# A change to a kernel

A Trainium2 kernel in Tile for eight cores. Each change is traced through the code before it is run; then its result is given, and at the end why.

## The inputs

The reference program's inputs, by name, type and shape, before any split over the cores:

~~~text
L0_attn_a_x: bfloat16 [2, 2048, 256]
L0_attn_a_w_qkv: bfloat16 [256, 768]
L0_attn_a_w_out: bfloat16 [256, 256]
L0_attn_a_pos_bias: bfloat16 [44, 16]
L0_attn_a_scale_embed: bfloat16 [44, 16]
L0_attn_a_if_gain: bfloat16 [16]
L0_attn_b_Wqkv: bfloat16 [256, 768]
L0_attn_b_Wo: bfloat16 [256, 256]
L0_ffn_W1: bfloat16 [8, 1024, 256]
L0_ffn_b1: bfloat16 [8, 1024]
L0_ffn_W2: bfloat16 [8, 256, 1024]
L0_ffn_b2: bfloat16 [8, 256]
~~~

## The kernel

This version passes the check below.

~~~python
import numpy as np
import ml_dtypes
import concourse.bass as bass
from concourse import mybir
BF = mybir.dt.bfloat16
F32 = mybir.dt.float32
AF = mybir.ActivationFunctionType
ALU = mybir.AluOpType
GROUP = [list(range(8))]
DIAG = [128, 96, 384]
EPS = 1e-5
LO, HI = 1e-26, 1e26
def input_shard_spec():
    w = ("core_a", "core_b", "hbm")
    return {
        "L0_ffn_W1": (w, None, None),
        "L0_ffn_b1": (w, None),
        "L0_ffn_W2": (w, None, None),
        "L0_ffn_b2": (w, None),
    }
def _consts():
    p = np.arange(128)
    c = {}
    c["ident"] = np.eye(128)
    e = np.arange(16)
    c["hmask"] = np.concatenate([p[:, None] // 16 + 8 * ct == e[None, :] for ct in range(2)], 1).astype(float)
    c["pmask"] = ((p[:, None] // 16) % 2 == np.arange(2)[None, :]).astype(float)
    gs = np.zeros((128, 128))
    gm = np.zeros((128, 2))
    for h in range(16):
        gs[h, p // 16 == h % 8] = 1.0
        gm[h, h // 8] = 1.0
    c["gsel"] = gs
    c["gmask"] = gm
    return c
BANKS = [[0, 1, 2], [3, 4, 10], [5, 6, 7], [8, 9]]
def _rope():
    inv = 1.0 / 10000.0 ** (np.arange(0, 16, 2, dtype=np.float32) / 16)
    fr = np.outer(np.arange(2048, dtype=np.float32), inv)
    emb = np.concatenate([fr, fr], -1)
    e = np.arange(128) % 16
    tab = np.stack([np.cos(emb).T[e], np.sin(emb).T[e]], 1)
    return tab.reshape(128, 2, 4, 512).transpose(2, 0, 1, 3)
def kernel(tc, ins, outs):
    nc = tc.nc
    bf = ml_dtypes.bfloat16
    cdict = _consts()
    offs, n = {}, 0
    for k, v in cdict.items():
        offs[k] = (n, n + v.shape[1])
        n += v.shape[1]
    cb_dram = nc.inline_tensor(np.concatenate(list(cdict.values()), 1).astype(bf), name="cbf")
    rope_dram = nc.inline_tensor(_rope().astype(bf), name="crope")
    indc = np.zeros((11, 4, 3))
    for b, gs in enumerate(BANKS):
        for u, g in enumerate(gs):
            indc[g, b, u] = 1.0
    ind_dram = nc.inline_tensor(indc.astype(bf), name="cind")
    fl = np.ones((8, 128, 2), np.float32)
    for r in (0, 4):
        fl[r, :, 0] = 0.0
        fl[r, :96, 1] = 0.0
    flag_dram = nc.inline_tensor(fl, name="cflag")
    deltas = list(range(41)) + DIAG
    tt = np.arange(512).reshape(4, 128).T
    neg_dram = nc.inline_tensor(np.where(tt[:, :, None] < np.array(deltas), -1e30, 0.0).astype(np.float32), name="cneg")
    x_d = ins["L0_attn_a_x"].rearrange("b t c -> (b t) c")
    out_d = outs[0].rearrange("b t c -> (b t) c")
    pid = nc.sync.partition_id()
    pidv = nc.vector.partition_id()
    with tc.sbuf_pool(name="per", bufs=1) as per, tc.sbuf_pool(name="wk", bufs=2) as wk, \
            tc.psum_pool(name="psm", bufs=1) as psm, \
            tc.tile_pool(name="dr", bufs=1, space=bass.MemoryType.DRAM) as dr:
        cnt = [0]
        state = {"mm": [6, 7, 0, 1], "i": 0}
        def bank(b, shape, dt=F32):
            cnt[0] += 1
            return psm.tile(shape, dt, name=f"ps{cnt[0]}", offset=2048 * b)
        def mm(shape, dt=F32):
            l = state["mm"]
            state["i"] += 1
            return bank(l[state["i"] % len(l)], shape, dt)
        def AP(t, dims):
            return bass.AP(tensor=t.tensor, offset=t.offset, ap=[list(t.ap[0])] + dims)
        xb = per.tile([128, 7, 256], BF, name="xb")
        hs = nc.s_assert_within((pid * 512 + 3712) & 4095, 0, 3712,
                                skip_runtime_bounds_check_because="a multiple of 512 plus 128, modulo 4096, is at most 3712")
        nc.sync.dma_start(out=xb[:, 0:3, :], in_=x_d[bass.ds(hs, 384), :].rearrange("(n p) c -> p n c", p=128))
        x_own = x_d[bass.ds(pid * 512, 512), :].rearrange("(n p) c -> p n c", p=128)
        nc.sync.dma_start(out=xb[:, 3:4, :], in_=x_own[:, 0:1, :])
        nc.sync.dma_start(out=xb[:, 4:7, :], in_=x_own[:, 1:4, :])
        flg = per.tile([128, 2], F32, name="flg")
        nc.sync.dma_start(out=flg[:], in_=flag_dram[bass.ds(pid, 1), :, :].rearrange("o p c -> (o p) c"))
        cb = per.tile([128, n], BF, name="cb")
        nc.scalar.dma_start(out=cb[:], in_=cb_dram[:, :])
        wa = per.tile([128, 2, 768], BF, name="wa")
        nc.scalar.dma_start(out=wa[:], in_=ins["L0_attn_a_w_qkv"].rearrange("(k p) n -> p k n", p=128))
        sem_in = per.tile([44, 16], BF, name="sem_in")
        nc.scalar.dma_start(out=sem_in[:], in_=ins["L0_attn_a_scale_embed"][:, :])
        warm = per.tile([1, 1], F32, name="warm")
        nc.vector.memset(warm[:], 0.0)
        nc.scalar.activation(warm[:], warm[:], AF.Exp)
        pbx = per.tile([11, 4, 32], BF, name="pbx")
        nc.vector.memset(pbx[:], 0.0)
        pb_d = ins["L0_attn_a_pos_bias"]
        for par in range(2):
            nc.sync.dma_start(out=pbx[5 * par:5 * par + 5, :, 0:16], in_=pb_d[0:40, :].rearrange("(g j u) h -> u g j h", g=5, u=2)[par])
        nc.sync.dma_start(out=pbx[10:11, :, 0:16], in_=pb_d[40:44, :].rearrange("(o j) h -> o j h", o=1))
        ind = per.tile([11, 4, 3], BF, name="ind")
        nc.sync.dma_start(out=ind[:], in_=ind_dram[:, :, :])
        gain = per.tile([16, 1], BF, name="gain")
        nc.sync.dma_start(out=gain[:], in_=ins["L0_attn_a_if_gain"].rearrange("(a b) -> a b", b=1))
        z = wk.tile([128, 2688], BF, name="Ph", bufs=3)
        nc.gpsimd.memset(z[:], 0.0)
        Dm = [dr.tile([128, 2688], BF, name=f"Dm{i}") for i in range(4)]
        Dh = dr.tile([40, 1280], BF, name="Dh")
        nc.sync.dma_start(out=Dh[:, :], in_=z[0:40, 0:1280])
        nc.sync.dma_start(out=Dm[0][:, :], in_=z[:])
        w12 = wk.tile([128, 2, 2048], BF, name="every")
        w1 = w12[:, 0, :].rearrange("p (a b) -> p a b", a=8)
        w2 = w12[:, 1, :].rearrange("p (a b) -> p a b", a=2)
        nc.sync.dma_start(out=w1, in_=ins["L0_ffn_W1"].rearrange("g (k p) n -> p (g k) n", p=128))
        nc.sync.dma_start(out=w2, in_=ins["L0_ffn_W2"].rearrange("g (k p) n -> p (g k) n", p=128))
        wo_raw = per.tile([128, 2, 256], BF, name="wo_raw")
        nc.sync.dma_start(out=wo_raw[:], in_=ins["L0_attn_a_w_out"].rearrange("(k p) n -> p k n", p=128))
        b1n = per.tile([8, 128], BF, name="b1n")
        nc.sync.dma_start(out=b1n[:], in_=ins["L0_ffn_b1"].rearrange("g (k p) -> (g k) p", p=128))
        b2 = per.tile([1, 256], BF, name="b2")
        nc.sync.dma_start(out=b2[:], in_=ins["L0_ffn_b2"][:, :])
        wbq = per.tile([128, 2, 768], BF, name="wbq")
        nc.sync.dma_start(out=wbq[:], in_=ins["L0_attn_b_Wqkv"].rearrange("(k p) n -> p k n", p=128))
        tabs = per.tile([128, 2, 512], BF, name="tabs")
        nc.sync.dma_start(out=tabs[:], in_=rope_dram[bass.ds(pid & 3, 1), :, :, :].rearrange("o p s t -> (o p) s t"))
        wob = per.tile([128, 2, 256], BF, name="wob")
        nc.sync.dma_start(out=wob[:], in_=ins["L0_attn_b_Wo"].rearrange("(k p) n -> p k n", p=128))
        for i in range(1, 4):
            nc.sync.dma_start(out=Dm[i][:, :], in_=z[:])
        def C(k):
            return cb[:, offs[k][0]:offs[k][1]]
        ident = C("ident")
        nhalf = per.tile([128, 8], F32, name="nhalf")
        nc.vector.memset(nhalf[:], -0.5)
        ones1 = per.tile([1, 168], BF, name="ones1")
        nc.vector.memset(ones1[:], 1.0)
        zrow = per.tile([1, 272], BF, name="zrow")
        nc.vector.memset(zrow[:], 0.0)
        onec = per.tile([128, 1], BF, name="onec")
        nc.vector.memset(onec[:], 1.0)
        kT = per.tile([128, 2, 896], BF, name="kT")
        qe = per.tile([128, 2, 600], BF, name="qe")
        qo = per.tile([128, 2, 600], BF, name="qo")
        for t_ in (qe, qo):
            nc.vector.memset(t_[:, :, 0:40], 0.0)
            nc.vector.memset(t_[:, :, 548:600], 0.0)
        VB = [per.tile([128, 4, 16, 17], BF, name=f"VB{c}") for c in range(4)]
        V = per.tile([128, 12, 16, 17], BF, name="V")
        nc.gpsimd.memset(V[:, :, :, 16:17], 1.0)
        for c in range(4):
            nc.gpsimd.memset(VB[c][:, :, :, 16:17], 1.0)
        pmf = per.tile([128, 2], F32, name="pmf")
        nc.gpsimd.tensor_copy(pmf[:], C("pmask"))
        recs = per.tile([128, 8, 16], F32, name="recs")
        okt = per.tile([128, 8, 16], BF, name="okt")
        x1 = per.tile([128, 4, 256], F32, name="x1")
        x2 = per.tile([128, 4, 256], F32, name="x2")
        M = per.tile([128, 2, 256], BF, name="M")
        bM = per.tile([1, 256], BF, name="bM")
        woa = per.tile([128, 2, 256], BF, name="woa")
        def ln_stats(xs, nb, nm):
            st = wk.tile([128, nb, 6], F32, name="st" + nm)
            mv = wk.tile([128, nb, 2], F32, name="mv" + nm)
            for b in range(nb):
                nc.vector.bn_stats(st[:, b, :], xs(b))
            for b in range(nb):
                nc.vector.bn_aggr(mv[:, b, :], st[:, b, :])
            ve = wk.tile([128, nb], F32, name="ve" + nm)
            nc.vector.tensor_scalar(ve[:], mv[:, :, 1], EPS, None, op0=ALU.add)
            return mv, ve
        def rstd(ve, nb, nm):
            rs = wk.tile([128, nb], F32, name="rs" + nm)
            nc.gpsimd.tensor_tensor(rs[:], ve[:], nhalf[:, 0:nb], op=ALU.pow)
            return rs
        def copy(act, dst, src):
            (nc.scalar.copy if act else nc.vector.tensor_copy)(dst, src)
        xT = per.tile([128, 2, 896], BF, name="xT")
        lnA = {}
        def stats_a(bl, nm):
            mv, ve = ln_stats(lambda b: xb[:, bl[b], :], len(bl), nm)
            rs = rstd(ve, len(bl), nm)
            for i, b in enumerate(bl):
                lnA[b] = (mv[:, i, 0:1], rs[:, i:i + 1])
        def norm_a(bl):
            tps = []
            for b, act in bl:
                xn = wk.tile([128, 256], BF, name="xna", bufs=4)
                nc.vector.tensor_scalar(xn[:], xb[:, b, :], *lnA[b], op0=ALU.subtract, op1=ALU.mult)
                tp = mm([128, 2, 128], BF)
                for k in range(2):
                    nc.tensor.transpose(tp[:, k, :], xn[:, 128 * k:128 * k + 128], ident)
                if act:
                    nc.scalar.copy(xT[:, :, 128 * b:128 * b + 128], tp[:])
                else:
                    tps.append((b, tp))
            for b, tp in tps:
                nc.vector.tensor_copy(xT[:, :, 128 * b:128 * b + 128], tp[:])
        def qproj(ct, a, b):
            ps = mm([128, 512])
            for k in range(2):
                nc.tensor.matmul(ps[:, 0:b - a], lhsT=wa[:, k, 128 * ct:128 * ct + 128], rhs=xT[:, k, 384 + a:384 + b], start=(k == 0), stop=(k == 1))
            copy(a > 0, qe[:, ct, 40 + a:40 + b], ps[:, 0:b - a])
            return lambda: nc.scalar.copy(qo[:, ct, 39 + a:39 + b], ps[:, 0:b - a])
        def kproj(ct, a, b, parts):
            ps = mm([128, 512])
            for k in range(2):
                nc.tensor.matmul(ps[:, 0:b - a], lhsT=wa[:, k, 256 + 128 * ct:384 + 128 * ct], rhs=xT[:, k, a:b], start=(k == 0), stop=(k == 1))
            return [lambda u=u, v=v: nc.scalar.copy(kT[:, ct, u:v], ps[:, u - a:v - a]) for (u, v) in parts]
        def vproj(b):
            a, nt = (128 * b, 128) if b < 7 else ((384 - 96 + 128 * (b - 7), 128) if b < 11 else (344, 40))
            ps = mm([128, 256])
            for k in range(2):
                nc.tensor.matmul(ps[0:nt, :], lhsT=xT[:, k, a:a + nt], rhs=wa[:, k, 512:768], start=(k == 0), stop=(k == 1))
            src = ps[0:nt, :].rearrange("p (h d) -> p h d", d=16)
            if b in (0, 1, 2, 7, 11):
                f = 1 if b == 7 else 0
                nc.scalar.activation(V[0:nt, b, :, 0:16], src, AF.Copy, scale=flg[0:nt, f:f + 1])
            else:
                nc.scalar.copy(V[0:nt, b, :, 0:16], src)
        wse = per.tile([128, 2, 44, 16], BF, name="wse")
        def prep_wse():
            sprep = per.tile([44, 8, 16], BF, name="sprep")
            nc.gpsimd.tensor_copy(sprep[:], AP(sem_in[:], [[0, 8], [1, 16]]))
            seps = mm([128, 64])
            nc.tensor.matmul(seps[:, 0:44], lhsT=sprep[:].rearrange("p a b -> p (a b)"), rhs=ident[0:44, 0:44], start=True, stop=True)
            sew = per.tile([128, 44], F32, name="sew")
            def scale():
                nc.vector.tensor_scalar(sew[:], seps[:, 0:44], 1.0, 0.25, op0=ALU.add, op1=ALU.mult)
            def rest():
                for ct in range(2):
                    nc.gpsimd.tensor_tensor(wse[:, ct], AP(C("hmask")[:, 16 * ct:16 * ct + 16], [[0, 44], [1, 16]]), AP(sew[:], [[1, 44], [0, 16]]), op=ALU.mult)
                for b in (0, 1, 2, 7, 11):
                    f = 1 if b == 7 else 0
                    nc.gpsimd.tensor_scalar(V[:, b, :, 16], V[:, b, :, 16], flg[:, f:f + 1], None, op0=ALU.mult)
            return scale, rest
        def prep_ffn():
            w2T = wk.tile([128, 8, 256], BF, name="w2T", bufs=1)
            for o8 in range(8):
                tp = mm([128, 2, 128], BF)
                for k in range(2):
                    nc.tensor.transpose(tp[:, k, :], w2[:, k, 128 * o8:128 * o8 + 128], ident)
                nc.scalar.copy(w2T[:, o8, :].rearrange("p (a b) -> p a b", a=2), tp[:])
            b1p = mm([128, 8], BF)
            nc.tensor.transpose(b1p[:], b1n[:], ident[0:8, 0:8])
            b1T = per.tile([128, 8], BF, name="b1T")
            nc.scalar.copy(b1T[:], b1p[:])
            yield
            for k in range(2):
                ps = mm([128, 256])
                for o8 in range(8):
                    nc.tensor.matmul(ps[:], lhsT=w1[:, o8, 128 * k:128 * k + 128], rhs=w2T[:, o8, :], start=(o8 == 0), stop=(o8 == 7))
                nc.scalar.copy(M[:, k, :], ps[:])
                yield
            ps = mm([1, 256])
            for o8 in range(8):
                nc.tensor.matmul(ps[:], lhsT=b1T[:, o8:o8 + 1], rhs=w2T[:, o8, :], start=(o8 == 0), stop=False)
                if o8 == 3:
                    yield
            nc.tensor.matmul(ps[:], lhsT=ident[0:1, 0:1], rhs=b2[:], start=False, stop=True)
            nc.scalar.copy(bM[:], ps[:])
        def prep_woa():
            gps = mm([128, 2])
            nc.tensor.matmul(gps[:], lhsT=C("gsel")[0:16, :], rhs=grhs[:], start=True, stop=True)
            gv = per.tile([128, 2], F32, name="gv")
            nc.scalar.copy(gv[:], gps[:])
            for k in range(2):
                nc.scalar.activation(woa[:, k, :], wo_raw[:, k, :], AF.Copy, scale=gv[:, k:k + 1])
        bMb = per.tile([128, 256], F32, name="bMb")
        def prep_bmb():
            ps = mm([128, 256])
            nc.tensor.matmul(ps[:], lhsT=ones1[:, 0:128], rhs=bM[:], start=True, stop=True)
            nc.scalar.copy(bMb[:], ps[:])
        wrot = per.tile([128, 2, 2, 16, 16], BF, name="wrot")
        grhs = per.tile([16, 2], BF, name="grhs")
        def prep_gain():
            gf = per.tile([16, 1], F32, name="gf")
            nc.gpsimd.tensor_copy(gf[:], gain[:])
            nc.gpsimd.tensor_scalar(grhs[:], C("gmask")[0:16, :], gf[:, 0:1], None, op0=ALU.mult)
        def prep_wrot():
            for k in range(2):
                src = wbq[:, k, 0:512].rearrange("p (w h d) -> p w h d", d=16, w=2)
                nc.gpsimd.tensor_scalar(wrot[:, k, :, :, 0:8], src[:, :, :, 8:16], -1.0, None, op0=ALU.mult)
                nc.gpsimd.tensor_copy(wrot[:, k, :, :, 8:16], src[:, :, :, 0:8])
        Phs, prods, pts = {}, {}, {}
        Phh = per.tile([40, 80, 16], BF, name="Phh")
        def products(i, ct, fine=False):
            n0 = 168 if i == 0 else 128
            s_lo = -40 if i == 0 else 128 * i
            d = n0 - 128
            prod = wk.tile([128, 44, 168], BF, name="prod", bufs=3)
            prods[i, ct] = prod
            kd = kT[:, ct, 384 + 128 * i - 128:384 + 128 * i]
            qd = qe[:, ct, 40 + 128 * i:168 + 128 * i]
            if d:
                nc.gpsimd.memset(prod[:, 41:44, 0:d], 0.0)
            nc.gpsimd.tensor_tensor(prod[:, 41:43, d:n0], AP(qd, [[0, 2], [1, 128]]), AP(kd, [[32, 2], [1, 128]]), op=ALU.mult)
            nc.gpsimd.tensor_tensor(prod[:, 43, d:n0], qd, kT[:, ct, 128 * i:128 + 128 * i], op=ALU.mult)
            for par in range(2):
                ns = 21 - par
                qs = (qe, qo)[par][:, ct, s_lo + 40:s_lo + 40 + n0]
                kk = kT[:, ct, 384 + s_lo:384 + s_lo + n0]
                pieces = [(nc.vector, 0, 8), (nc.vector, 8, ns)]
                if ct == 1 and par == 1:
                    pieces = [(nc.gpsimd, 16, 20), (nc.vector, 0, 8), (nc.vector, 8, 16)]
                if fine:
                    pieces = [(e, j, min(j + 4, b_)) for (e, a_, b_) in pieces for j in range(a_, b_, 4)]
                for (eng, j0, j1) in pieces:
                    eng.tensor_tensor(prod[:, par + 2 * j0:par + 2 * j1 - 1:2, 0:n0],
                                      bass.AP(tensor=qs.tensor, offset=qs.offset + 2 * j0, ap=[list(qs.ap[0]), [2, j1 - j0], [1, n0]]),
                                      AP(kk, [[0, j1 - j0], [1, n0]]), op=ALU.mult)
                    if eng is nc.vector:
                        yield
        SLOTS = [[8 * g + 2 * j for j in range(4)] for g in range(5)] + [[8 * g + 2 * j + 1 for j in range(4)] for g in range(5)] + [[40, 41, 42, 43]]
        scs, pTs = {}, {}
        def scores(i, ct):
            n0 = 168 if i == 0 else 128
            if ct == 0:
                scs[i] = [bank(2 + b, [128, 3, 168]) for b in range(4)]
                pTs[i] = wk.tile([128, 11, 168], BF, name="pT", bufs=1)
                for b in range(4):
                    nc.tensor.matmul(scs[i][b][:].rearrange("p a b -> p (a b)"), lhsT=pbx[:].rearrange("g a b -> g (a b)"), rhs=AP(ind[:, b, :], [[1, 3], [0, 168]]), start=True, stop=False, skip_group_check=True)
            for b, gs in enumerate(BANKS):
                for u, g in enumerate(gs):
                    for j, sl in enumerate(SLOTS[g]):
                        nc.tensor.matmul(scs[i][b][32 * j:32 * j + 16, u, 0:n0], lhsT=wse[:, ct, sl, :], rhs=prods[i, ct][:, sl, 0:n0],
                                         start=False, stop=(ct == 1), skip_group_check=True, tile_position=(0, 32 * j))
                if ct == 1:
                    for u, g in enumerate(gs):
                        if u == 0 and g != gs[-1] and gs[1] == g + 1:
                            m = 3 if gs[-1] == g + 2 else 2
                            nc.scalar.activation(pTs[i][:, g:g + m, 0:n0], scs[i][b][:, 0:m, 0:n0], AF.Exp)
                        elif g == 10:
                            nc.scalar.activation(pTs[i][:, g, 0:n0], scs[i][b][:, u, 0:n0], AF.Exp)
        def scores_late(i):
            pTs[i] = wk.tile([128, 11, 168], BF, name="pT", bufs=1)
            for b, gs in enumerate(BANKS):
                sc = bank(5, [128, 3, 168])
                nc.tensor.matmul(sc[:].rearrange("p a b -> p (a b)"), lhsT=pbx[:].rearrange("g a b -> g (a b)"), rhs=AP(ind[:, b, :], [[1, 3], [0, 168]]), start=True, stop=False, skip_group_check=True)
                for ct in range(2):
                    for u, g in enumerate(gs):
                        for j, sl in enumerate(SLOTS[g]):
                            nc.tensor.matmul(sc[32 * j:32 * j + 16, u, 0:128], lhsT=wse[:, ct, sl, :], rhs=prods[i, ct][:, sl, 0:128],
                                             start=False, stop=(ct == 1), skip_group_check=True, tile_position=(0, 32 * j))
                    if ct == 0:
                        yield
                m = 2 if gs[-1] == 10 else len(gs)
                nc.scalar.activation(pTs[i][:, gs[0]:gs[0] + m, 0:128], sc[:, 0:m, 0:128], AF.Exp)
                if m < len(gs):
                    nc.scalar.activation(pTs[i][:, 10, 0:128], sc[:, m, 0:128], AF.Exp)
                yield
        def to_keys(i, bks=(0, 1), act=True):
            jobs = [("m", 40 if i == 0 else 0, 128, bks)]
            if i == 0:
                jobs.append(("h", 0, 40, (6, 7)))
            todo = []
            for (nm, lo, nt, bb) in jobs:
                pts[i, nm] = pt = wk.tile([nt, 704], BF, name="pt" + nm)
                tp = [bank(b_, [128, 8, 4, 32], BF) for b_ in bb]
                for u, gs in enumerate(([0, 1, 2, 3, 4, 10], [5, 6, 7, 8, 9])):
                    for v, g in enumerate(gs):
                        nc.tensor.transpose(tp[u][0:nt, v].rearrange("p a b -> p (a b)"), pTs[i][:, g, lo:lo + nt], ident)
                copy(act, AP(pt[:], [[128, 5], [32, 4], [1, 16]]), tp[0][0:nt, 0:5, :, 0:16])
                copy(act, AP(pt[:, 640:704], [[16, 4], [1, 16]]), tp[0][0:nt, 5, :, 0:16])
                copy(act, AP(pt[:, 16:704], [[128, 5], [32, 4], [1, 16]]), tp[1][0:nt, 0:5, :, 0:16])
                hold = Phh
                if nm == "m":
                    hold = Phs[i] = wk.tile([128, 168, 16], BF, name="Ph", bufs=3)
                todo.append((Dm[i][:, :] if nm == "m" else Dh[:, :], 2688 if nm == "m" else 1280, pt, nt, hold))
            for (dram, pitch, pt, nt, hold) in todo:
                sk = bass.AP(tensor=dram.tensor, offset=dram.offset, ap=[[pitch + 16, nt], [1, 656]])
                nc.sync.dma_start(out=sk, in_=pt[0:nt, 0:656])
            for (dram, pitch, pt, nt, hold) in todo:
                nc.sync.dma_start(out=hold[:].rearrange("p t h -> p (t h)"), in_=dram)
        xg = per.tile([128, 4, 2, 128], BF, name="xg")
        def attn_out(src, wo, xres, xdst, nm, bk, act, ok=None):
            rec = recs[:, ok] if ok is not None else wk.tile([128, 16], F32, name="rec" + nm)[:]
            nc.vector.reciprocal(rec, src[:, :, 16])
            at = wk.tile([128, 16, 16], BF, name="at" + nm)
            nc.vector.tensor_tensor(at[:], src[:, :, 0:16], AP(rec, [[1, 16], [0, 16]]), op=ALU.mult)
            yield
            tp = bank(bk, [128, 2, 128], BF)
            for k in range(2):
                nc.tensor.transpose(tp[:, k, :], at[:, 8 * k:8 * k + 8, :].rearrange("p a b -> p (a b)"), ident)
            aT = wk.tile([128, 2, 128], BF, name="aT" + nm)
            copy(act, aT[:], tp[:])
            yield
            ps = bank(bk, [128, 256])
            for k in range(2):
                nc.tensor.matmul(ps[:], lhsT=aT[:, k, :], rhs=wo[:, k, :], start=(k == 0), stop=(k == 1))
            nc.vector.tensor_tensor(xdst, ps[:], xres, op=ALU.add)
        def ffn_blk(x, dst, nm, bk, act):
            mv, ve = ln_stats(lambda b: x, 1, nm)
            xc = wk.tile([128, 256], BF, name="xc" + nm)
            nc.vector.tensor_scalar(xc[:], x, mv[:, 0, 0:1], None, op0=ALU.subtract)
            rs = rstd(ve, 1, nm)
            yield
            x1b = wk.tile([128, 256], F32, name="xb" + nm)
            nc.gpsimd.tensor_tensor(x1b[:], x, bMb[:], op=ALU.add)
            tp = bank(bk, [128, 2, 128], BF)
            for k in range(2):
                nc.tensor.transpose(tp[:, k, :], xc[:, 128 * k:128 * k + 128], ident)
            xT_ = wk.tile([128, 2, 128], BF, name="fT" + nm)
            copy(act, xT_[:], tp[:])
            yield
            ps = bank(bk, [128, 256])
            for k in range(2):
                nc.tensor.matmul(ps[:], lhsT=xT_[:, k, :], rhs=M[:, k, :], start=(k == 0), stop=(k == 1))
            nc.vector.scalar_tensor_tensor(out=dst, in0=ps[:], scalar=rs[:, 0:1], in1=x1b[:], op0=ALU.mult, op1=ALU.add)
        QM = per.tile([128, 4, 2, 2, 128], BF, name="QM")
        KT = [per.tile([128, 4, 2, 128], BF, name=f"KT{c}") for c in range(4)]
        acc = [per.tile([128, 16, 17], F32, name=f"acc{q}") for q in range(4)]
        accd = set()
        arrived = {}
        def gather(dst, src):
            with tc.collective(replica_groups=GROUP, shared_outs=[dst[:]], sems=1) as cc:
                (recv,) = cc.sems
                cc.remote_dma_broadcast_einops(dst[:], src, remote_sem=recv, repeat="R p f -> S p R f")
                cc.wait_inc(recv, 16, acquire=[dst[:]])
        def rope_mm(c, w, bk):
            ps = bank(bk, [128, 2, 2, 128])
            for ct in range(2):
                for k in range(2):
                    o_ = 256 * w + 128 * ct
                    nc.tensor.matmul(ps[:, 0, ct, :], lhsT=wbq[:, k, o_:o_ + 128], rhs=xg[:, c, k, :], start=(k == 0), stop=(k == 1))
                for k in range(2):
                    nc.tensor.matmul(ps[:, 1, ct, :], lhsT=wrot[:, k, w, 8 * ct:8 * ct + 8, :].rearrange("p a b -> p (a b)"),
                                     rhs=xg[:, c, k, :], start=(k == 0), stop=(k == 1))
            return ps
        def rope_ew(c, ps, dst):
            m_ = wk.tile([128, 2, 2, 128], BF, name="ropem")
            for s in range(2):
                nc.vector.tensor_tensor(m_[:, s], ps[:, s], AP(tabs[:, s, 128 * c:128 * c + 128], [[0, 2], [1, 128]]), op=ALU.mult)
            nc.vector.tensor_tensor(dst, m_[:, 0], m_[:, 1], op=ALU.add)
        def chain(i):
            bk = 6 + i % 2
            Wd = wk.tile([128, 3, 16, 17], BF, name="Wd")
            for di in range(3):
                vb = {0: 2, 1: 7, 2: 0}[di] + i
                pp_ = pts[i, "m"][:, 656 + 16 * di:672 + 16 * di]
                nc.gpsimd.tensor_tensor(Wd[:, di], V[:, vb], AP(pp_, [[1, 16], [0, 17]]), op=ALU.mult)
            yield
            o = bank(bk, [128, 16, 17])
            of = o[:].rearrange("p h e -> p (h e)")
            for di in range(3):
                nc.tensor.matmul(of, lhsT=ident, rhs=Wd[:, di].rearrange("p h e -> p (h e)"), start=(di == 0), stop=False, skip_group_check=True)
            yield
            for h in range(16):
                if i == 0:
                    nc.tensor.matmul(o[0:40, h, :], lhsT=Phh[:, 40:80, h], rhs=V[0:40, 11, h, :], start=False, stop=False, skip_group_check=True)
                else:
                    nc.tensor.matmul(o[0:40, h, :], lhsT=Phs[i - 1][:, 128:168, h], rhs=V[:, 2 + i, h, :], start=False, stop=False, skip_group_check=True)
            yield
            for h in range(16):
                nc.tensor.matmul(o[:, h, :], lhsT=Phs[i][:, 0:128, h], rhs=V[:, 3 + i, h, :], start=False, stop=(h == 15), skip_group_check=True)
                if h == 7 and i >= 2:
                    yield
            yield
            yield from post(i, o, i)
        def post(i, o, ok=None):
            bk = 6 + i % 2
            act = i <= 1
            yield from attn_out(o, woa, xb[:, 3 + i, :], x1[:, i, :], "A", bk, act, ok)
            yield from ffn_blk(x1[:, i, :], x2[:, i, :], "f", bk, act)
            mv, ve = ln_stats(lambda b: x2[:, i, :], 1, "g")
            rs = rstd(ve, 1, "g")
            yield
            xn = wk.tile([128, 256], BF, name="xng")
            nc.vector.tensor_scalar(xn[:], x2[:, i, :], mv[:, 0, 0:1], rs[:, 0:1], op0=ALU.subtract, op1=ALU.mult)
            yield
            tp = bank(bk, [128, 2, 128], BF)
            for k in range(2):
                nc.tensor.transpose(tp[:, k, :], xn[:, 128 * k:128 * k + 128], ident)
            copy(act, xg[:, i], tp[:])
            yield
            kv = wk.tile([128, 512], BF, name="kv")
            every = wk.tile([128, 8, 512], BF, name="every")
            psv = bank((0, 4, bk, bk)[i], [128, 256])
            if i < 2:
                ps = rope_mm(i, 1, bk)
            for k in range(2):
                nc.tensor.matmul(psv[:], lhsT=xg[:, i, k, :], rhs=wbq[:, k, 512:768], start=(k == 0), stop=(k == 1))
            if i >= 2:
                copy(act, kv[:, 256:512], psv[:])
                yield
                ps = rope_mm(i, 1, bk)
            rope_ew(i, ps, kv[:, 0:256].rearrange("p (a b) -> p a b", a=2))
            if i < 2:
                copy(act, kv[:, 256:512], psv[:])
            arrived[i] = every
            gather(every, kv[:])
            yield
            ps = rope_mm(i, 0, 1 if i == 0 else bk)
            qr = wk.tile([128, 2, 128], BF, name="qr")
            rope_ew(i, ps, qr[:])
            for par in range(2):
                nc.vector.tensor_scalar(QM[:, i, :, par, :], qr[:], pmf[:, par:par + 1], None, op0=ALU.mult)
        base = nc.s_assert_within(pidv & 4, 0, 4, skip_runtime_bounds_check_because="only bit 2 is kept")
        def unpack(c, parts=(0, 1)):
            if 0 in parts:
                nc.vector.tensor_copy(KT[c][:].rearrange("p s a t -> p s (a t)"), arrived[c][:, bass.ds(base, 4), 0:256])
            if 1 in parts:
                nc.vector.tensor_copy(VB[c][:, :, :, 0:16], arrived[c][:, bass.ds(base, 4), 256:512].rearrange("p s (h d) -> p s h d", d=16))
        tile_no = [0]
        bg = []
        def stream(passes):
            tiles = []
            for n_, (q, ks, last) in enumerate(passes):
                tl = [(c, ct, gp, sp) for c in ks for ct in range(2) for gp in range(2) for sp in range(2)]
                ps_ = {"q": q, "bank": 4 + n_ % 2, "last": last}
                tiles += [(ps_, t, j == 0, j == len(tl) - 1) for j, t in enumerate(tl)]
            pend = []
            def flush(ps_, t, first, last, pt):
                c, ct, gp, sp = t
                q = ps_["q"]
                if first:
                    ps_["O"] = bank(ps_["bank"], [128, 16, 17])
                    nc.tensor.matmul(ps_["O"][:].rearrange("p h e -> p (h e)"), lhsT=ones1[:, 0:128], rhs=zrow[:], start=True, stop=False, skip_group_check=True)
                O = ps_["O"]
                for u in range(2):
                    for s in range(2):
                        for par in range(2):
                            h = 8 * ct + 2 * (2 * gp + u) + par
                            nc.tensor.matmul(O[:, h, :], lhsT=pt[:, u, s, par, :], rhs=VB[c][:, 2 * sp + s, h, :],
                                             start=False, stop=(last and u + s + par == 3), skip_group_check=True)
                if last:
                    if q in accd:
                        nc.vector.tensor_tensor(acc[q][:], O[:], acc[q][:], op=ALU.add)
                    elif not ps_["last"]:
                        nc.vector.tensor_copy(acc[q][:], O[:])
                        accd.add(q)
                    if ps_["last"]:
                        bg.append(tail(q, src=acc[q] if q in accd else O))
            for (ps_, t, first, last) in tiles:
                c, ct, gp, sp = t
                st = bank(2 * (tile_no[0] % 2), [128, 2, 2, 2, 128])
                tile_no[0] += 1
                for s in range(2):
                    for u in range(2):
                        p0 = 32 * (2 * gp + u)
                        nc.tensor.matmul(st[:, u, s], lhsT=KT[c][p0:p0 + 32, 2 * sp + s, ct, :],
                                         rhs=QM[p0:p0 + 32, ps_["q"], ct], start=True, stop=True)
                pt = wk.tile([128, 2, 2, 2, 128], BF, name="pb", bufs=4)
                nc.scalar.activation(pt[:], st[:], AF.Exp, scale=0.25)
                pend.append((ps_, t, first, last, pt))
                if len(pend) > 2:
                    flush(*pend.pop(0))
                yield
            while pend:
                flush(*pend.pop(0))
        def tail(q, fast=True, src=None):
            bk = 6 + q % 2
            act = q == 3
            x3 = wk.tile([128, 256], F32, name="x3")
            yield from attn_out(src or acc[q], wob, x2[:, q, :], x3[:], "B", bk, act, 4 + q if fast else None)
            w = 258 if fast and q == 3 else 256
            fin = wk.tile([128, 258], BF, name="fin")
            if w > 256:
                nc.gpsimd.memset(fin[:, 256:258], 0.0)
                cl = wk.tile([128, 8, 16], F32, name="cl", bufs=1)
                nc.vector.tensor_scalar(cl[:], recs[:], LO, HI, op0=ALU.max, op1=ALU.min)
                nc.vector.tensor_tensor(okt[:], cl[:], recs[:], op=ALU.is_equal)
                nc.vector.tensor_reduce(fin[:, 256:257], okt[:].rearrange("p a b -> p (a b)"), mybir.AxisListType.X, ALU.min)
            yield from ffn_blk(x3[:], fin[:, 0:256], "t", bk, act)
            ev = wk.tile([128, 8, w], BF, name="every")
            gather(ev, fin[:, 0:w])
            yield
            if w > 256:
                arrived["ok"] = ev
            nc.sync.dma_start(out=out_d[:, :].rearrange("(r i p) c -> i p r c", r=8, p=128)[q], in_=ev[:, :, 0:256])
        def shifted_a(i, Vd, pbrow, neg):
            sc = bank(0, [128, 2, 512])
            for b in range(2):
                nc.tensor.matmul(sc[:, b, 0:352], lhsT=ones1[:, 0:128], rhs=pbrow[:, 352 * b:352 * b + 352], start=True, stop=False, skip_group_check=True)
            for ct in range(2):
                for sl, dl in enumerate(deltas):
                    pr = wk.tile([128, 256], BF, name="xng")
                    k0 = 384 + 128 * i - dl
                    nc.vector.tensor_tensor(pr[:, 0:128], qe[:, ct, 40 + 128 * i:168 + 128 * i], kT[:, ct, k0:k0 + 128], op=ALU.mult)
                    c0 = 16 * (sl % 22)
                    nc.tensor.matmul(sc[:, sl // 22, c0:c0 + 16], lhsT=pr[:, 0:128], rhs=wse[:, ct, sl, :], start=False, stop=(ct == 1), skip_group_check=True)
            ss = wk.tile([128, 44, 16], F32, name="prod", bufs=3)
            for b in range(2):
                nc.vector.tensor_tensor(ss[:, 22 * b:22 * b + 22], sc[:, b, 0:352].rearrange("p (s h) -> p s h", h=16),
                                        AP(neg[:, i, 22 * b:22 * b + 22], [[1, 22], [0, 16]]), op=ALU.add)
            mx = wk.tile([128, 16], F32, name="recA")
            nc.vector.tensor_reduce(mx[:], ss[:].rearrange("p s h -> p h s"), mybir.AxisListType.X, ALU.max)
            nc.vector.tensor_tensor(ss[:], ss[:], AP(mx[:], [[0, 44], [1, 16]]), op=ALU.subtract)
            nc.scalar.activation(ss[:], ss[:], AF.Exp)
            o = wk.tile([128, 16, 17], F32, name="every")
            for sl, dl in enumerate(deltas):
                vs = wk.tile([128, 16, 17], BF, name="pb", bufs=4)
                r0 = 384 + 128 * i - dl
                nc.sync.dma_start(out=vs[:].rearrange("p h e -> p (h e)"), in_=Vd[r0:r0 + 128, :])
                pv = o if sl == 0 else wk.tile([128, 16, 17], F32, name="Wd")
                nc.vector.tensor_tensor(pv[:], vs[:], AP(ss[:, sl, :], [[1, 16], [0, 17]]), op=ALU.mult)
                if sl:
                    nc.vector.tensor_tensor(o[:], o[:], pv[:], op=ALU.add)
            return o
        def shifted_b(q):
            O = bank(4, [128, 16, 17])
            nc.tensor.matmul(O[:].rearrange("p h e -> p (h e)"), lhsT=ones1[:, 0:128], rhs=zrow[:], start=True, stop=False, skip_group_check=True)
            for h in range(16):
                ct, p0, par = h // 8, 32 * ((h % 8) // 2), h % 2
                S = bank(0, [128, 4, 512])
                for c in range(4):
                    nc.tensor.matmul(S[:, c].rearrange("p (s t) -> p s t", s=4), lhsT=QM[p0:p0 + 32, q, ct, par, :], rhs=KT[c][p0:p0 + 32, :, ct, :], start=True, stop=True)
                mx = wk.tile([128, 1], F32, name="mxB")
                nc.vector.tensor_reduce(mx[:], S[:].rearrange("p c t -> p (c t)"), mybir.AxisListType.X, ALU.max)
                nc.vector.tensor_scalar(mx[:], mx[:], -0.25, None, op0=ALU.mult)
                pq = wk.tile([128, 2048], BF, name="Ph", bufs=3)
                nc.scalar.activation(pq[:], S[:].rearrange("p c t -> p (c t)"), AF.Exp, bias=mx[:, 0:1], scale=0.25)
                pk = wk.tile([128, 16, 128], BF, name="Ph", bufs=3)
                for u in range(2):
                    tp = bank(5 + u, [128, 8, 128], BF)
                    for j in range(8):
                        nc.tensor.transpose(tp[:, j, :], pq[:, 1024 * u + 128 * j:1024 * u + 128 * j + 128], ident)
                    nc.vector.tensor_copy(pk[:, 8 * u:8 * u + 8, :], tp[:])
                for j in range(16):
                    nc.tensor.matmul(O[:, h, :], lhsT=pk[:, j, :], rhs=VB[j // 4][:, j % 4, h, :], start=False, stop=(j == 15), skip_group_check=True)
            nc.vector.tensor_copy(acc[q][:], O[:])
        def shifted():
            Vd = dr.tile([896, 272], BF, name="Vd")
            nc.sync.dma_start(out=Vd[:, :].rearrange("(n p) c -> p n c", p=128), in_=V[:, 0:7].rearrange("p n h e -> p n (h e)"))
            neg = wk.tile([128, 4, 44], F32, name="Ph", bufs=3)
            nc.sync.dma_start(out=neg[:], in_=neg_dram[:, :, :])
            nf = wk.tile([128, 1], F32, name="mxB")
            nc.vector.tensor_scalar(nf[:], flg[:, 0:1], -1.0, 1.0, op0=ALU.mult, op1=ALU.add)
            nc.vector.tensor_scalar(neg[:], neg[:], nf[:, 0:1], None, op0=ALU.mult)
            pbrow = wk.tile([1, 704], BF, name="pT", bufs=1)
            nc.sync.dma_start(out=pbrow[:], in_=pb_d[:, :].rearrange("(o j) h -> o (j h)", o=1))
            for i in range(4):
                run(post(i, shifted_a(i, Vd, pbrow, neg)))
                unpack(i)
            for q in range(4):
                shifted_b(q)
                run(tail(q, False))
        def run(g, k=1000):
            for _ in range(k):
                if next(g, "end") == "end":
                    return False
            return True
        with tc.manual_schedule(engines={mybir.EngineType.PE, mybir.EngineType.Activation, mybir.EngineType.DVE,
                                         mybir.EngineType.Pool, mybir.EngineType.SP}):
            state["mm"] = [6, 7, 0, 1, 2, 3, 4]
            scale, rest = prep_wse()
            wps = bank(5, [128, 512])
            for _ in range(10):
                nc.tensor.matmul(wps[:], lhsT=z[:, 0:128], rhs=z[:, 0:512], start=True, stop=True)
            stats_a([2, 1, 0, 3, 4], "a")
            scale()
            stats_a([5, 6], "b")
            rest()
            norm_a([(3, True), (4, True), (2, True), (0, False), (1, True), (5, False), (6, True)])
            kqs = []
            for ct in range(2):
                kc = kproj(ct, 0, 512, [(256, 512), (0, 256)])
                kc[0]()
                qproj(ct, 0, 256)()
                kqs.append(kc[1])
            for f in kqs:
                f()
            run(products(0, 0))
            for b in (11, 3, 2, 7, 0):
                vproj(b)
            for ct in range(2):
                kproj(ct, 512, 896, [(512, 896)])[0]()
                qproj(ct, 256, 512)()
            state["mm"] = [6, 7, 0, 1]
            run(products(0, 1))
            prep_wrot()
            prep_gain()
            junk = wk.tile([128, 1], BF, name="junk", bufs=1)
            nc.vector.tensor_copy(junk[:], cb[:, bass.ds(base, 1)])
            scores(0, 0)
            pf = prep_ffn()
            run(pf, 1)
            ch = [chain(i) for i in range(4)]
            run(products(1, 0))
            state["mm"] = [6, 7]
            scores(0, 1)
            to_keys(0)
            run(products(1, 1))
            run(ch[0], 1)
            scores(1, 0)
            run(pf, 1)
            prep_woa()
            scores(1, 1)
            to_keys(1)
            run(products(2, 0))
            run(products(2, 1))
            run(pf)
            prep_bmb()
            p3 = products(3, 0, True)
            run(p3, 6)
            def go(*steps):
                for c in steps:
                    run(ch[c], 1)
            state["mm"] = [0, 1, 2, 3]
            go(0, 0, 0, 0, 0)
            for b in (4, 8, 1):
                vproj(b)
            go(1, 0, 1, 0, 0, 1, 1, 0, 1, 0, 1, 0, 1, 0, 1)
            scores(2, 0)
            go(1)
            scores(2, 1)
            to_keys(2)
            for b in (5, 9, 6, 10):
                vproj(b)
            go(2)
            unpack(0, [0])
            go(1)
            unpack(0, [1])
            def wait_tile(n_):
                while tile_no[0] < n_:
                    yield
            def side():
                yield from p3
                yield from products(3, 1)
                yield from scores_late(3)
                to_keys(3, (5, 5), False)
            def main():
                yield from ch[1]
                yield from wait_tile(tile_no[0] + 4)
                unpack(1)
                yield from wait_tile(9)
                yield from ch[2]
                yield from wait_tile(tile_no[0] + 6)
                unpack(2)
                yield from wait_tile(24)
                yield from ch[3]
                yield from wait_tile(tile_no[0] + 6)
                unpack(3)
            bg += [side(), main()]
            def pump():
                for g in bg[:2]:
                    if not run(g, 1):
                        bg.remove(g)
            for _ in stream([(0, [0, 1], False), (1, [0, 1, 2], False), (0, [2, 3], True), (1, [3], True),
                             (2, [0, 1, 2, 3], True), (3, [0, 1, 2, 3], True)]):
                pump()
            while bg:
                pump()
            ps = bank(7, [1, 8])
            nc.tensor.matmul(ps[:], lhsT=onec[:], rhs=arrived["ok"][:, :, 256], start=True, stop=True)
            bad = per.tile([1, 1], mybir.dt.int32, name="bad")
            sm = per.tile([1, 1], F32, name="sm")
            nc.vector.tensor_reduce(sm[:], ps[:], mybir.AxisListType.X, ALU.add)
            nc.vector.tensor_scalar(bad[:], sm[:], 1023.5, None, op0=ALU.is_lt)
        rb = nc.values_load(bad[0:1, 0:1], min_val=0, max_val=1, skip_runtime_bounds_check_because="the result of a comparison")
        with tc.If(rb > 0):
            shifted()
~~~

## The check

Each version is built for the chip and then run in the instruction-level simulator with its race detector on. The run must end, and the outputs must be finite and agree with the reference within bounds. A version can fail by a data race, a semaphore race, a deadlock, NaN or inf, wrong values, a read of memory that it has not written, or a refusal by the build. The simulator fills memory that was never written with NaN and refuses most reads of bytes that still belong to an earlier tile. Tile gives a tile its slot at its first write; tiles of one tag take their slots in the order in which the code first writes them, while other ready work may be reordered; a deadlock over slots is found when the kernel is built.

## Change 1, to the kernel above

~~~diff
--- before.py
+++ after.py
@@ -326,7 +326,7 @@
                 scs[i] = [bank(2 + b, [128, 3, 168]) for b in range(4)]
                 pTs[i] = wk.tile([128, 11, 168], BF, name="pT", bufs=1)
                 for b in range(4):
-                    nc.tensor.matmul(scs[i][b][:].rearrange("p a b -> p (a b)"), lhsT=pbx[:].rearrange("g a b -> g (a b)"), rhs=AP(ind[:, b, :], [[1, 3], [0, 168]]), start=True, stop=False, skip_group_check=True)
+                    nc.tensor.matmul(scs[i][b][:, :, 0:n0], lhsT=pbx[:].rearrange("g a b -> g (a b)"), rhs=AP(ind[:, b, :], [[1, 3], [0, n0]]), start=True, stop=False, skip_group_check=True)
             for b, gs in enumerate(BANKS):
                 for u, g in enumerate(gs):
                     for j, sl in enumerate(SLOTS[g]):
@@ -339,11 +339,13 @@
                             nc.scalar.activation(pTs[i][:, g:g + m, 0:n0], scs[i][b][:, 0:m, 0:n0], AF.Exp)
                         elif g == 10:
                             nc.scalar.activation(pTs[i][:, g, 0:n0], scs[i][b][:, u, 0:n0], AF.Exp)
+                if b == 1:
+                    yield
         def scores_late(i):
             pTs[i] = wk.tile([128, 11, 168], BF, name="pT", bufs=1)
             for b, gs in enumerate(BANKS):
                 sc = bank(5, [128, 3, 168])
-                nc.tensor.matmul(sc[:].rearrange("p a b -> p (a b)"), lhsT=pbx[:].rearrange("g a b -> g (a b)"), rhs=AP(ind[:, b, :], [[1, 3], [0, 168]]), start=True, stop=False, skip_group_check=True)
+                nc.tensor.matmul(sc[:, :, 0:128], lhsT=pbx[:].rearrange("g a b -> g (a b)"), rhs=AP(ind[:, b, :], [[1, 3], [0, 128]]), start=True, stop=False, skip_group_check=True)
                 for ct in range(2):
                     for u, g in enumerate(gs):
                         for j, sl in enumerate(SLOTS[g]):
@@ -497,7 +499,7 @@
             arrived[i] = every
             gather(every, kv[:])
             yield
-            ps = rope_mm(i, 0, 1 if i == 0 else bk)
+            ps = rope_mm(i, 0, bk)
             qr = wk.tile([128, 2, 128], BF, name="qr")
             rope_ew(i, ps, qr[:])
             for par in range(2):
@@ -679,45 +681,63 @@
             prep_gain()
             junk = wk.tile([128, 1], BF, name="junk", bufs=1)
             nc.vector.tensor_copy(junk[:], cb[:, bass.ds(base, 1)])
-            scores(0, 0)
+            run(scores(0, 0))
             pf = prep_ffn()
             run(pf, 1)
             ch = [chain(i) for i in range(4)]
             run(products(1, 0))
             state["mm"] = [6, 7]
-            scores(0, 1)
+            run(scores(0, 1))
             to_keys(0)
             run(products(1, 1))
             run(ch[0], 1)
-            scores(1, 0)
+            run(scores(1, 0))
             run(pf, 1)
             prep_woa()
-            scores(1, 1)
+            run(scores(1, 1))
             to_keys(1)
             run(products(2, 0))
             run(products(2, 1))
             run(pf)
             prep_bmb()
+            state["mm"] = [0, 1, 2, 3]
+            for b in (4, 8, 1):
+                vproj(b)
             p3 = products(3, 0, True)
             run(p3, 6)
             def go(*steps):
                 for c in steps:
                     run(ch[c], 1)
-            state["mm"] = [0, 1, 2, 3]
-            go(0, 0, 0, 0, 0)
-            for b in (4, 8, 1):
-                vproj(b)
-            go(1, 0, 1, 0, 0, 1, 1, 0, 1, 0, 1, 0, 1, 0, 1)
-            scores(2, 0)
+            def keep_warm(k):
+                wps_ = bank(1, [128, 512])
+                for _ in range(k):
+                    nc.tensor.matmul(wps_[:], lhsT=ident, rhs=wa[:, 0, 0:512], start=True, stop=True)
             go(1)
-            scores(2, 1)
-            to_keys(2)
+            go(0, 0, 0, 0)
+            keep_warm(3)
+            go(0)
+            s20, s21 = scores(2, 0), scores(2, 1)
+            run(s20, 1)
+            go(0)
+            run(s20)
+            go(1, 0)
+            keep_warm(2)
+            go(0)
+            run(s21)
+            go(1, 1)
+            keep_warm(2)
+            go(0, 1, 0, 1)
+            keep_warm(1)
+            go(0, 1)
+            to_keys(2, (2, 3))
+            go(0, 1)
+            keep_warm(2)
+            go(1)
+            state["mm"] = [0, 2, 3, 4]
             for b in (5, 9, 6, 10):
                 vproj(b)
             go(2)
-            unpack(0, [0])
-            go(1)
-            unpack(0, [1])
+            unpack(0)
             def wait_tile(n_):
                 while tile_no[0] < n_:
                     yield
~~~

### Trace

1. The diff, hunk by hunk.
 - `scores`: the bias matmul writes `[:, :, 0:n0]` of each of banks 2-5 instead of all 504 columns.
 - `scores` becomes a generator with one yield, after `b == 1`.
 - `scores_late`: the bias matmul writes columns 0:128 in bank 5.
 - `post`: the q rope uses `bk` for every i; for i = 0 it used bank 1.
 - Schedule: `scores` is wrapped in `run`; `vproj` of 4, 8, 1 moves ahead of `p3`; `keep_warm` writes bank 1; the chain steps are reordered; `to_keys(2, (2, 3))`; `mm` becomes `[0, 2, 3, 4]`; `unpack(0)` is issued whole; the last `go(1)` goes away.

2. Does the narrower bias leave unwritten columns that are read? For i = 1, n0 = 128 and the output is [128, 3, 128], 384 fp32, inside one 2 KiB bank. The rhs `[[1, 3], [0, n0]]` has the same 384 columns. The lhsT has 4*32 = 128 columns, so all 128 partitions are written. The exps read `0:m, 0:n0` and `u, 0:n0`, all within that. `to_keys` reads `pTs[i][:, g, lo:lo + nt]`, with 0:128 for i > 0 and 40:168 plus 0:40 for i = 0, where n0 = 168. `scores_late` reads 0:128 only. The Trainium skill's PSUM page says a first matmul of a group clears the written-bits of the whole bank in the quadrants it writes and sets those of the elements it writes; all four quadrants are written in columns 0:n0, so later `start=False` matmuls there add to the bias. Closed by the matching `0:n0`.

3. Does the generator still run fully? `run(scores(0, 0))` allows 1000 steps, so both halves are emitted. For i = 2, `run(s20, 1)` allocates banks 2-5, issues four biases and the ct 0 matmuls of b 0 and 1; `run(s20)` does b 2 and 3; `run(s21)` does ct 1 and the exps. Between them run only ch0 steps 7-9 (bank 6), ch1 step 2 (bank 7) and `keep_warm` (bank 1). No tile in banks 2-5 is opened there. `pTs[2]` is first written in `s21`, after `to_keys(1)` has read `pTs[1]`, so the single `pT` slot is free.

4. `keep_warm`: lhsT `ident` is [128, 128] bf16, rhs `wa[:, 0, 0:512]` is 512 columns, output one bank. Bank 1 was last used by a `vproj` tile or `to_keys(1)`, whose readers are already issued. The tile has no reader, so its last write ends it. The next user is the stream's `st` in banks 0-1, on the same engine.

5. Reordered V reads. ch1 step 1 reads V blocks 3, 8, 1 through `vb`; 8, 1 and 4 are now projected before it. ch2 step 1 reads 4, 9, 2, after `vproj(9)`. `Wd` has two slots: ch0's and ch1's are both held until step 2 of each, and ch2's comes after both. No wait is circular here.

6. The q rope of i = 0 in bank 6: step 13's `rope_mm` follows `rope_ew` of step 12, which reads the earlier bank 6 tile on DVE and is already issued. `to_keys(2, (2, 3))` follows the exps of `s21`, and its copies precede `vproj` in banks 0, 2, 3, 4. Fine.

7. Where does each chain stand when the stream starts? The yields of `chain(1)`: 1 Wd, 2 identity, 3 halo, 4 main (no inner yield for i < 2), 5 `at`, 6 `aT`, 7 x1 and centring, 8 `xT_`, 9 x2 and rs, 10 `xn`, 11 `xg`, 12 `psv` and `gather`, then the q rope.
 Before the change: the long `go` has eight 1s, then `go(1)` after `scores(2, 0)` and `go(1)` after `unpack(0, [0])`, ten steps in all.
 After the change: `go(1)` 1; `go(1, 0)` 2; `go(1, 1)` 4; `go(0, 1, 0, 1)` 6; `go(0, 1)` 7; `go(0, 1)` 8; `go(1)` 9. Nine steps, so one more is left to `main`.
 ch0 runs 1, then 4, 1, 1, 1, 1, 2, 1, 1, giving 13: finished.

8. Does the one-step delay matter? `psv = bank((0, 4, bk, bk)[i], [128, 256])` puts chain 1's `psv` in bank 4. The stream's pass 0 has `"bank": 4 + n_ % 2` = 4 for its `O`. `flush` runs at `if len(pend) > 2`, before the yield.
 Passing code: tile 0, pump gives step 11; tile 1, pump gives step 12, with `psv` written and copied in bank 4; tile 2 makes pend 3, and `flush` opens `O` in bank 4 after it.
 Changed code: tile 0, pump gives step 10; tile 1 gives step 11; tile 2 makes pend 3, `flush` opens `O` in bank 4 with the zero matmul and 8 value matmuls; then the pump gives step 12, which opens `psv` in bank 4.

9. Is `O` finished by then? Pass 0 is `(0, [0, 1], False)`: 2*2*2*2 = 16 tiles. Only tile 0 has been flushed. Tiles 1 to 15 still add to `O`, and `nc.vector.tensor_copy(acc[q][:], O[:])` comes only with the last flush. So `O` is live across the `psv` write, at the same offset 2048*4; 1 KiB of `psv` overlaps the 1088 bytes of `O`.

10. What follows? `psv`'s first write needs the bytes that `O` holds, and these are released only after all of `O`'s accessors, the DVE copy included. That copy needs the value matmuls of tiles 1-15, which stand behind `psv`'s matmul in PE program order under `manual_schedule`; the Trainium skill's PSUM page says matmuls start and complete in program order. PE waits at `psv` for the copy, and the copy waits for PE: a cycle. The later tiles also need `KT[1]`, which `unpack(1)` fills only after chain 1's gather, behind the same `psv`.

11. Remaining places. Chains 2 and 3 put `psv` in banks 6 and 7, away from the stream's 4 and 5. `scores_late` uses bank 5 against pass 1's `O`, with steps of `side` timed by pumps; `p3` has still run 6 steps beforehand, so that timing is unchanged.

12. Weighing: score columns, V blocks and warm matmuls close. The bank 4 overlap is certain, since it follows from the emission order alone. It should show as a slot deadlock when the kernel is built; a smaller chance is that the overlap is let through and `O` is reported as reading or accumulating over another tile's bytes.

Verdict before the run: it deadlocks (chance of passing: 4 in 100).

### Result

The version deadlocked.

~~~text
concourse.bass_interp.DeadlockException: Deadlock detected!
Tile ps88_1188 (needed by I-1198, InstMatmult from kernel.py::491) is waiting for a slot of tag 'offset=8192 bytes=2048 bufs=1 align_bytes=32' of pool 'psm' (bufs=1); all of that tag's slots are held by ps87_1175.
If the tiles on a line above must be live at the same time, raise bufs= for their tag or give some of them another tag.
If tiles on the same bytes must be live at the same time, give one of them other bytes, for example with offset= or a larger ring window.
Core 0, ins I-1199, InstMatmult from kernel.py::491 deadlocked waiting for instruction I-1198, InstMatmult from kernel.py::491 to start in instruction I-1199
Core 0, ins I-1204, InstTensorCopy from kernel.py::184 deadlocked waiting for instruction I-1199, InstMatmult from kernel.py::491 to complete in instruction I-1204
Core 0, ins I-1207, InstRemoteDMABroadcastHostgenTriggerAnt from kernel.py::427 deadlocked waiting for instruction I-1204, InstTensorCopy from kernel.py::184 to complete in instruction I-1207
Core 0, ins I-1208, InstRemoteWaitInc from kernel.py::428 deadlocked waiting for instruction I-1207, InstRemoteDMABroadcastHostgenTriggerAnt from kernel.py::427 to complete in instruction I-1208
Core 0, ins I-1210, InstMatmult from kernel.py::550 deadlocked waiting for instruction I-1199, InstMatmult from kernel.py::491 to start in instruction I-1210
Core 0, ins I-1211, InstMatmult from kernel.py::550 deadlocked waiting for instruction I-1210, InstMatmult from kernel.py::550 to start in instruction I-1211
Core 0, ins I-1212, InstMatmult from kernel.py::550 deadlocked waiting for instruction I-1211, InstMatmult from kernel.py::550 to start in instruction I-1212
Core 0, ins I-1213, InstMatmult from kernel.py::550
~~~

## Trying a fix

Step 8 found it. The cycle starts at I-1198, chain 1's `psv` matmul (line 491): its tile ps88 needs offset 8192, bank 4, likely held by pass 0's `O` as ps87. A tenth chain 1 step before the stream supplies the missing order and keeps the banks.

~~~diff
--- before.py
+++ after.py
@@ -737,5 +737,5 @@
             for b in (5, 9, 6, 10):
                 vproj(b)
-            go(2)
+            go(2, 1)
             unpack(0)
             def wait_tile(n_):
~~~

Chain 1 now enters the stream with ten steps done, so pumps give step 11 after tile 0 and step 12 after tile 1; `psv` is written and copied before tile 2's flush opens `O` in bank 4. Step 10 only forms `xn` and opens no PSUM tile. `unpack(1)` returns to tile 7, before its first reader. The remaining risk is a fault of the reordered chain steps or `keep_warm` that the deadlock hid; the recount of slots shows none. Chance of passing: 90 in 100.

The patched version passed the check.

The run confirms that a tenth chain 1 step before the stream removes the cycle, and that the rest of the change passes the check; it proves no hunk alone, and the patched version was not run on a chip. The patch cures the fault and gives up one chain 1 step's overlap with the stream. The step could also join the `go(1)` before `vproj`. The forecast's "`unpack(1)` returns to tile 7" is off by one in its own count from tile 0: `tile_no[0]` is 7 after tile 6.

## Why change 1 failed

The rule is Tile's: a slot frees only after all accessors of the tile that holds it, and under `manual_schedule` PE follows the written order. A tile that PE first writes over a live one therefore waits for good when the live tile's last accessor needs PE work written later. Before the change nothing but the count of steps protected bank 4: `psv` was written and copied out before the first flush opened `O`.

On a chip. The build stops while the instructions are being ordered, so no program exists and nothing reaches a chip.

The trace in hindsight. The forecast of a deadlock was right. Steps 7 to 9 decided it, and a recount gives the same numbers, 13 steps for chain 0 included. The result settles step 12's doubt between a slot deadlock and a report of overlapping bytes. The first run could not test step 11, since the build stopped at this cycle. The patched version leaves `side` and its six earlier `p3` steps as they were, and its run passed, which agrees with that step.

To carry over. When a schedule change moves generator steps across the start of a stream, recount the steps already run and check that each step's fixed PSUM bank is not held by a tile that the stream opens before that step is emitted and still uses after it.
